# A change to a kernel

A Trainium2 kernel in raw Bass. Each change is traced through the code before it is run; then its result is given, and at the end why.

## The inputs

The reference program's inputs, by name, type and shape:

~~~text
x: float32 [1, 1024, 128]
ctx_1024: float32 [1, 6404, 128]
g_xattn: float32 [2]
g_ffn: float32 [2]
L0_xattn_Wq: float32 [128, 128]
L0_xattn_Wk: float32 [128, 128]
L0_xattn_Wv: float32 [128, 128]
L0_xattn_gru_wih: float32 [384, 128]
L0_xattn_gru_whh: float32 [384, 128]
L0_xattn_gru_bih: float32 [384]
L0_xattn_gru_bhh: float32 [384]
L0_xattn_slot_norm_w: float32 [128]
L0_xattn_input_norm_w: float32 [128]
L0_ffn_centroids: float32 [64, 128]
L0_ffn_expert_biases: float32 [64]
L0_ffn_Ws_up: float32 [128, 64]
L0_ffn_Ws_down: float32 [64, 128]
L0_ffn_W_up: float32 [64, 128, 64]
L0_ffn_W_down: float32 [64, 64, 128]
L1_xattn_Wq: float32 [128, 1024]
L1_xattn_Wkv: float32 [128, 2048]
L1_xattn_Wo: float32 [1024, 128]
L1_xattn_ln_g: float32 [128]
L1_xattn_ln_b: float32 [128]
L1_ffn_w_router: float32 [128, 8]
L1_ffn_w_gating: float32 [128, 8]
L1_ffn_w_gate: float32 [8, 128, 512]
L1_ffn_w_up: float32 [8, 128, 512]
L1_ffn_w_down: float32 [8, 512, 128]
~~~

## The kernel

This version passes the check below. Parts that the changes do not touch are left out, as marked.

~~~python
import math
import concourse.bass as bass
from concourse import mybir
from contextlib import ExitStack
FP32 = mybir.dt.float32
BF16 = mybir.dt.bfloat16
FP16 = mybir.dt.float16
ALU = mybir.AluOpType
ACT = mybir.ActivationFunctionType
AX = mybir.AxisListType
P = 128
D = 128
T = 1024
TT = T // P
M = 6404
GT = 4
G = -(-M // (P * GT))
MT = G * GT
MP = MT * P
FULL = M // P
TAIL = M - FULL * P
HEADS, DH = 16, 64
NITER = 3
SLOT_SCALE = D ** -0.5
HEAD_SCALE = DH ** -0.5
# ... lines 26 to 33 left out
CREDIT = 2
C_WIN, C_WSLOT, C_BIR, C_BIZ, C_BIN, C_BHR, C_BHZ, C_BHN, C_LNG, C_LNB = range(10)
def top(ap):
    return ap.bitcast(BF16).rearrange("p (n b) -> p b n", b=2)[:, 1, :]
def half(h):
    return slice(512 * h, 512 * h + 512)
def tile(i):
    return slice(P * i, P * i + P)
class Chain:
    def __init__(self, eng, sem, base=0):
        self.eng, self.sem, self.n = eng, sem, base
    def __call__(self, ins):
        self.n = self.n + 1
        ins.then_inc(self.sem, 1)
        self.eng.wait_ge(self.sem, self.n)
# ... lines 49 to 55 left out
def build(nc, x, ctx_rows, cols, gates, slot_w, cent_t, bias_e, wq1, wkv1, wo1, rout_w, ffn0_w, ffn1_w, out):
    with ExitStack() as stack:
# ... lines 58 to 66 left out
        k.ident_h = k.sb("ident_h", [P, P], FP16)
        k.mean_w = k.sb("mean_w", [P, P])
        k.zero_h = k.sb("zero_h", [P, 512], FP16)
# ... lines 70 to 79 left out
        k.e = k.sb("exps", [P, 2, T])
# ... lines 81 to 84 left out
        k.ps = stack.enter_context(nc.psum_tensor("ps", [P, 8, 512], FP32))
        with ExitStack() as l0:
# ... lines 87 to 91 left out
            with ExitStack() as at:
                slot_attention(k, at, slot_w)
# ... lines 94 to 114 left out
def prologue(k, scope, x, ctx_rows, cols, gates, cent_t, bias_e, rout_w):
    nc, ps = k.nc, k.ps
# ... lines 117 to 124 left out
    rn = k.sb("ctx_rn", [P, 2, GT, D], FP32, scope)
    ln = k.sb("ctx_ln", [P, 2, GT, D], FP32, scope)
# ... lines 127 to 135 left out
    def groups(eng, body):
        with eng.Fori(0, G // 2) as i:
            body(i * 2, 0)
            body(i * 2 + 1, 1)
        body(G - 1, 0)
    with nc.Block() as block:
        @block.sync
        def _(sp):
            body = ctx_rows[0, 0:FULL * P, :].rearrange("(j p) d -> p j d", p=P)
            last = ctx_rows[0, M - P:M, :]
# ... lines 146 to 148 left out
            for j in range(FULL, MT):
                sp.dma_start(rows[:, j, :], last).then_inc(ld_ctx[-1], 16)
# ... lines 151 to 155 left out
        def _(pool):
# ... lines 157 to 160 left out
            pool.tensor_copy(k.ident_h[:, :], k.ident[:, :]).then_inc(ready, 1)
# ... lines 162 to 166 left out
        def _(dve):
            chain = Chain(dve, d_ch)
            dve.memset(k.mean_w[:, :], 1.0 / D)
            dve.memset(k.zero_h[:, :], 0.0)
            dve.memset(k.eps5[:, :], 1e-5)
            chain(dve.memset(k.eps6[:, :], 1e-6))
            for c in range(MT // CH):
                dve.wait_ge(ld_ctx[c], 16 * (1 + (c == MT // CH - 1) * (MT - FULL)))
                with dve.Fori(CH * c, CH * c + CH) as j:
# ... lines 176 to 194 left out
            def rows_of(g, b):
                dve.wait_ge(pt_ready, g + 1)
                for u in range(GT):
                    j = g * GT + u
                    ins = dve.tensor_scalar(rn[:, b, u, :], rows[:, j, :], rms[:, bass.ds(j, 1)], None, ALU.mult)
                ins.then_inc(pn_ready, 1)
                dve.wait_ge(lt_ps, g + 1)
                for u in range(GT):
                    j = g * GT + u
                    ins = dve.tensor_scalar(ln[:, b, u, :], rows[:, j, :], lnr[:, bass.ds(j, 1)], lnm[:, bass.ds(j, 1)],
                                            ALU.mult, ALU.add)
                ins.then_inc(ln_ready, 1)
            def lows(g, b):
                dve.wait_ge(pth_done, g + 1)
                dve.tensor_tensor(k.ptl[:, bass.ds(g * 512, 512)], ps[:, b, :], k.pth[:, bass.ds(g * 512, 512)],
                                  ALU.subtract).then_inc(ptl_done, 1)
                dve.wait_ge(ch_done, g + 1)
                dve.tensor_tensor(k.cl[:, bass.ds(g * 512, 512)], lt[:, b, :], k.ch[:, bass.ds(g * 512, 512)],
                                  ALU.subtract).then_inc(cl_done, 1)
            rows_of(0, 0)
            with dve.Fori(0, G // 2) as i:
# ... lines 216 to 218 left out
            lows(G - 1, 0)
        @block.tensor
        def _(pe):
            pe.sem_inc(lt_ps, CREDIT)
            pe.sem_inc(pt_ready, CREDIT)
            pe.wait_ge(ready, 1)
            def turn(g, b):
                pe.wait_ge(pn_ready, g + 1)
                pe.wait_ge(ptl_done, g + 1)
                for u in range(GT):
# ... lines 229 to 232 left out
                for u in range(GT):
# ... lines 234 to 237 left out
        def _(act):
            act.sem_inc(lt_done, CREDIT)
            act.sem_inc(ptl_done, CREDIT)
            act.sem_inc(cl_done, CREDIT)
# ... lines 242 to 246 left out
            def split(g, b):
                for u in range(GT):
                    j = g * GT + u
                    act.activation(k.pn[:, j, 0:D], rows[:, j, :], ACT.Copy, scale=rms[:, bass.ds(j, 1)])
                act.wait_ge(pt_ready, g + 1 + CREDIT)
                act.activation(k.pth[:, bass.ds(g * 512, 512)], ps[:, b, :], ACT.Copy).then_inc(pth_done, 1)
                act.wait_ge(lt_ps, g + 1 + CREDIT)
                act.wait_ge(cl_done, g + 1)
                act.activation(lt[:, b, :], ps[:, 2 + b, :], ACT.Identity, bias=k.cols[:, C_LNB:C_LNB + 1],
                               scale=k.cols[:, C_LNG:C_LNG + 1]).then_inc(lt_done, 1)
                act.wait_ge(lt_done, g + 1 + CREDIT)
                act.activation(k.ch[:, bass.ds(g * 512, 512)], lt[:, b, :], ACT.Copy).then_inc(ch_done, 1)
# ... lines 259 to 264 left out
def norm_rows(k, scope, tag):
    nc, ps = k.nc, k.ps
# ... lines 267 to 270 left out
    with nc.Block() as block:
        @block.vector
        def _(dve):
# ... lines 274 to 286 left out
            for h in range(2):
                dve.wait_ge(hi_ready, h + 1)
                dve.tensor_tensor(k.xtl[:, half(h)], ps[:, h, :], k.xth[:, half(h)], ALU.subtract)
        @block.scalar
        def _(act):
            act.wait_ge(aggr_done, TT)
            act.activation(sd[:, 0, :], k.mv[:, :, 1], ACT.Sqrt, bias=k.eps5[:, :]).then_inc(sd_ready, 1)
            for h in range(2):
                act.wait_ge(turned, h + 1)
                act.activation(k.xt[:, half(h)], ps[:, h, :], ACT.Copy)
                act.activation(k.xth[:, half(h)], ps[:, h, :], ACT.Copy).then_inc(hi_ready, 1)
# ... lines 298 to 305 left out
    nc, ps = k.nc, k.ps
# ... lines 307 to 321 left out
def slot_attention(k, scope, slot_w):
    nc, ps = k.nc, k.ps
# ... lines 324 to 330 left out
    R = 4
# ... lines 332 to 335 left out
    nb = k.sb("slot_nb", [P, R, 1], FP32, scope)
# ... lines 337 to 343 left out
    s_ready, nb_ready, exp_done, el_ready, v_ready, pv_done, m_dve = (
# ... lines 345 to 347 left out
    acc = [ps[:, 4 + i // 3, (D + 1) * (i % 3):(D + 1) * (i % 3) + D + 1] for i in range(TT)]
    with nc.Block() as block:
# ... lines 350 to 354 left out
        def _(act):
            act.sem_inc(exp_done, CREDIT)
        @block.tensor
        def _(pe):
            pe.sem_inc(pv_done, R)
    with nc.Fori(0, NITER) as it:
        with nc.Block() as block:
            @block.scalar
            def _(act):
# ... lines 364 to 368 left out
                act.activation(t[2][:, :], t[1][:, :], ACT.Exp, scale=-0.5).then_inc(rs_ready, 1)
                for h in range(2):
                    act.wait_ge(q_ps, it * 2 + h + 1)
                    act.activation(t[1][:, half(h)], ps[:, 2 + h, :], ACT.Copy).then_inc(q_sb, 1)
                for h in range(2):
                    act.wait_ge(qf_ready, it * 2 + h + 1)
                    act.activation(qh[:, half(h)], t[0][:, half(h)], ACT.Copy).then_inc(qh_ready, 1)
            @block.vector
            def _(dve):
# ... lines 378 to 380 left out
                for h in range(2):
                    dve.wait_ge(qk_ps, it * 2 + h + 1)
                    dve.tensor_scalar(t[0][:, half(h)], ps[:, 4 + h, :], k.win_s[:, :], None,
                                      ALU.mult).then_inc(qf_ready, 1)
                for h in range(2):
                    dve.wait_ge(qh_ready, it * 2 + h + 1)
                    dve.tensor_tensor(ql[:, half(h)], t[0][:, half(h)], qh[:, half(h)], ALU.subtract)
            @block.tensor
            def _(pe):
                pe.wait_ge(sq_ready, it + 1)
                for h in range(2):
                    ins = pe.matmul(ps[:, h, :], k.mean_w[:, :], t[0][:, half(h)], start=True, stop=True)
                ins.then_inc(ss_ready, 1)
                pe.wait_ge(sn_ready, it + 1)
                for h in range(2):
                    pe.matmul(ps[:, 2 + h, :], wq, t[3][:, half(h)], start=True, stop=True).then_inc(q_ps, 1)
                for h in range(2):
                    pe.wait_ge(q_sb, it * 2 + h + 1)
                    pe.matmul(ps[:, 4 + h, :], wk, t[1][:, half(h)], start=True, stop=True).then_inc(qk_ps, 1)
        with nc.Block() as block:
            n0 = it * MT
            @block.tensor
            def _(pe):
                def scores(j, b):
                    pe.wait_ge(exp_done, n0 + j + 1)
                    cols_j = bass.ds(j * P, P)
                    for h in range(2):
                        pe.matmul(ps[:, 2 * b + h, :], k.pth[:, cols_j], qh[:, half(h)], start=True, stop=False)
                        pe.matmul(ps[:, 2 * b + h, :], k.pth[:, cols_j], ql[:, half(h)], start=False, stop=False)
                        ins = pe.matmul(ps[:, 2 * b + h, :], k.ptl[:, cols_j], qh[:, half(h)], start=False, stop=True)
                    ins.then_inc(s_ready, 1)
                def values(j, q):
                    pe.wait_ge(v_ready, n0 + j + 1)
                    pe.wait_ge(el_ready, n0 + j + 1)
                    for i in range(TT):
                        eh = top(e[:, q, tile(i)])
                        pe.matmul(acc[i], eh, vh[:, q, :], start=False, stop=False, skip_group_check=True)
                        pe.matmul(acc[i], eh, vl[:, q, :], start=False, stop=False, skip_group_check=True)
                        ins = pe.matmul(acc[i], el[:, q, tile(i)], vh[:, q, :], start=False, stop=False,
                                        skip_group_check=True)
                    ins.then_inc(pv_done, 1)
                for n in range(3):
                    pe.matmul(ps[:, 4 + n, :], k.zero_h[:, 0:P], k.zero_h[:, :], start=True, stop=False,
                              skip_group_check=True)
                for j in range(R - 1):
                    scores(j, j % 2)
                with pe.Fori(0, MT // R - 1) as i:
                    for q in range(R):
                        values(i * R + q, q)
                        scores(i * R + q + R - 1, (q + 1) % 2)
                for j in range(MT - R, MT):
                    values(j, j % R)
                    if j + R - 1 < MT:
                        scores(j + R - 1, (j + 1) % 2)
            @block.scalar
            def _(act):
                act.preload_act_table(ACT.Exp)
                with act.Fori(0, MT // R) as i:
                    for q in range(R):
# ... lines 440 to 442 left out
                        act.activation(e[:, q, :].rearrange("p (h n) -> p h n", h=2), ps[:, 2 * b:2 * b + 2, :],
                                       ACT.Exp, bias=nb[:, q, :], accum_out=sums[:, q, :]).then_inc(exp_done, 1)
            @block.gpsimd
            def _(pool):
                with pool.Fori(0, MT // R) as i:
                    for q in range(R):
                        pool.wait_ge(exp_done, n0 + i * R + q + 1 + CREDIT)
# ... lines 450 to 452 left out
            def _(dve):
                STEPS = 4
                def shift(j, q, n):
                    dve.wait_ge(s_ready, n0 + j + 1)
                    dve.tensor_reduce(mx[:, q, :], ps[:, 2 * (q % 2):2 * (q % 2) + 2, :], AX.XY, ALU.max).then_inc(m_dve, 1)
                    dve.wait_ge(m_dve, n + 1)
                    dve.tensor_scalar(nb[:, q, :], mx[:, q, :], -1.0, LIFT, ALU.mult, ALU.add).then_inc(nb_ready, 1)
                def scaled(j, q, n):
                    dve.wait_ge(exp_done, n0 + j + 1 + CREDIT)
# ... lines 462 to 472 left out
                with dve.Fori(0, MT // R - 1) as i:
# ... lines 474 to 483 left out
        with nc.Block() as block:
            r, z, hn_r, n_t, u_t = t[0], t[1], t[2], t[3], t[4]
            @block.vector
            def _(dve):
# ... lines 488 to 494 left out
                for i in range(TT):
                    dve.tensor_scalar(t[3][:, tile(i)], acc[i][:, 0:D], den[:, 1, i:i + 1], None,
# ... lines 497 to 509 left out
            def _(pe):
# ... lines 511 to 515 left out
                for h in range(2):
                    pe.wait_ge(ut_sb, it * 2 + h + 1)
                    pe.matmul(ps[:, 2 + h, :], wv, u_t[:, half(h)], start=True, stop=True).then_inc(up_ps, 1)
                pe.wait_ge(up_sb, it * 2 + 2)
                for h in range(2):
                    pe.matmul(ps[:, 4 + h, :], wih[2], t[2][:, half(h)], start=True, stop=True)
                    pe.matmul(ps[:, 6 + h, :], whh[2], slots[:, half(h)], start=True, stop=True)
                    for n in range(2):
                        pe.matmul(ps[:, 2 * n + h, :], wih[n], t[2][:, half(h)], start=True, stop=False)
                        ins = pe.matmul(ps[:, 2 * n + h, :], whh[n], slots[:, half(h)], start=False, stop=True)
                    ins.then_inc(gate_ps, 1)
            @block.scalar
            def _(act):
                for h in range(2):
                    act.wait_ge(ut_ps, it * 2 + h + 1)
                    act.activation(u_t[:, half(h)], ps[:, h, :], ACT.Copy,
                                   scale=k.cols[:, C_WIN:C_WIN + 1]).then_inc(ut_sb, 1)
                for h in range(2):
                    act.wait_ge(up_ps, it * 2 + h + 1)
                    act.activation(t[2][:, half(h)], ps[:, 2 + h, :], ACT.Copy).then_inc(up_sb, 1)
# ... lines 536 to 543 left out
def widen(k, scope, tag, cwt, weigh):
    nc, ps = k.nc, k.ps
    turned, hi_ready = k.sem(f"{tag}_turned"), k.sem(f"{tag}_hi")
    with nc.Block() as block:
# ... lines 548 to 553 left out
        def _(act):
            act.wait_ge(turned, 1)
            act.activation(cwt[:, 0, :].rearrange("p (h n) -> p h n", h=2), ps[:, 0:2, :], ACT.Copy).then_inc(hi_ready, 1)
# ... lines 557 to 561 left out
def top_experts(k, scope, cwt):
    nc, ps = k.nc, k.ps
# ... lines 564 to 571 left out
    with nc.Block() as block:
# ... lines 573 to 578 left out
        def _(act):
            act.wait_ge(d_ch, 1)
            act.activation(sig[:, :, :], aff, ACT.Exp, scale=-1.0).then_inc(e_ready, 1)
# ... lines 582 to 587 left out
        def _(dve):
# ... lines 589 to 602 left out
            chain(dve.tensor_reduce(total[:, 0, :], sig[:, :, :], AX.X, ALU.add))
# ... lines 604 to 609 left out
def soft_experts(k, scope, cwt):
    nc, ps = k.nc, k.ps
# ... lines 612 to 620 left out
    with nc.Block() as block:
# ... lines 622 to 628 left out
        def _(act):
            act.wait_ge(x_ready, 1)
            act.activation(prob[:, :, 0, :], logit[:, :, 0, :], ACT.Exp)
            act.activation(prob[:, :, 1, :], logit[:, :, 1, :], ACT.Exp, scale=10.0).then_inc(e_ready, 1)
# ... lines 633 to 636 left out
        def _(dve):
            chain = Chain(dve, d_ch)
            dve.wait_ge(lg_ready, 1)
            chain(dve.tensor_reduce(mx[:, :, :], lg, AX.X, ALU.max))
# ... lines 641 to 643 left out
            chain(dve.tensor_reduce(total[:, 0, :, :], prob[:, :, :, :], AX.X, ALU.add))
# ... lines 645 to 648 left out
            chain(dve.tensor_reduce(cs[:, 0, :], cw[:, :, :], AX.X, ALU.add))
# ... lines 650 to 655 left out
def experts(k, scope, tag, cwt, w_dram, gate):
    nc, ps = k.nc, k.ps
# ... lines 658 to 678 left out
    assert nch % STEP == 0
    with nc.Block() as block:
# ... lines 681 to 692 left out
        def _(pe):
            pe.sem_inc(down_done, CREDIT)
        @block.vector
        def _(dve):
            dve.sem_inc(a_ready, CREDIT)
    with nc.Block() as block:
        def bodies(eng, body):
            with eng.Fori(0, BODIES) as i:
# ... lines 701 to 703 left out
        def _(sp):
# ... lines 705 to 708 left out
            with sp.Fori(1, nch // RAW) as i:
                for r in range(RAW):
                    sp.wait_ge(wl_ready, (i - 1) * RAW + r + 1)
                    sp.dma_start(raw[:, r, :], w_dram[bass.ds(i * RAW + r, 1)].rearrange("c p n -> (c p) n")).then_inc(ld[r], 16)
# ... lines 713 to 718 left out
        def split_loop(eng, weights, halves):
# ... lines 720 to 722 left out
            with eng.Fori(0, n) as i:
# ... lines 724 to 739 left out
                    pool.wait_ge(down_done, n + 1)
                    pool.tensor_tensor(al[:, h, :], a[:, h, :], ah[:, h, :], ALU.subtract).then_inc(al_ready, 1)
            split_loop(pool, low, halves)
        @block.scalar
        def _(act):
            def high(c, r, loaded):
                act.wait_ge(ld[r], loaded)
                if not isinstance(c, int) or c >= AHEAD:
                    act.wait_ge(down_done, c * 2 - 2 * AHEAD)
                act.activation(wh[:, r, :], raw[:, r, :], ACT.Copy).then_inc(wh_ready, 1)
            def halves(c):
                for h in range(2):
                    n = c * 2 + h
                    act.wait_ge(up_ready, n + 1)
                    act.wait_ge(a_ready, n + 1)
                    act.activation(inner[:, h, :], ps[:, h, :], ACT.Silu).then_inc(in_ready, 1)
                for h in range(2):
                    n = c * 2 + h
                    act.wait_ge(a_ready, n + 1 + CREDIT)
                    act.wait_ge(down_done, n + 1)
                    act.activation(ah[:, h, :], a[:, h, :], ACT.Copy).then_inc(ah_ready, 1)
            act.preload_act_table(ACT.Silu)
            split_loop(act, high, halves)
            act.wait_ge(down_done, 2 * nch + CREDIT)
            act.activation(y[:, :].rearrange("p (h n) -> p h n", h=2), ps[:, 6:8, :], ACT.Copy)
        @block.vector
        def _(dve):
            def weigh(c, s):
                for h in range(2):
                    n = c * 2 + h
                    dve.wait_ge(in_ready, n + 1)
                    if gated:
                        dve.tensor_tensor(inner[:, h, :], inner[:, h, :], ps[:, 2 + h, :], ALU.mult).then_inc(m_ready, 1)
                        dve.wait_ge(m_ready, n + 1)
                    dve.wait_ge(down_done, n + 1)
                    dve.tensor_tensor(a[:, h, :], inner[:, h, :], ps[:, SPREAD + h, :], ALU.mult).then_inc(a_ready, 1)
            bodies(dve, weigh)
        @block.tensor
        def _(pe):
            def product(bank, w, h, first, last):
                b = w[0]
                pe.matmul(ps[:, bank, :], wh[:, b, w[1]], k.xth[:, half(h)], start=True, stop=False)
                pe.matmul(ps[:, bank, :], wh[:, b, w[1]], k.xtl[:, half(h)], start=False, stop=False)
                return pe.matmul(ps[:, bank, :], wl[:, b, w[1]], k.xth[:, half(h)], start=False, stop=True)
            def up(c, b, pick_at):
                pe.wait_ge(wl_ready, c + 1)
                for h in range(2):
                    pe.wait_ge(a_ready, c * 2 + h + 1)
                    for m in range(nw - 1):
                        product(2 * m + h, (b, slice(m * P, m * P + P)), h, True, True)
                    pe.matmul(ps[:, SPREAD + h, :], pick[:, pick_at, :], cwt[:, 0, half(h)], start=True, stop=False)
                    pe.matmul(ps[:, SPREAD + h, :], pick[:, pick_at, :], cwt[:, 1, half(h)], start=False,
                              stop=True).then_inc(up_ready, 1)
            def down(c, b):
                for h in range(2):
                    pe.wait_ge(al_ready, c * 2 + h + 1)
                    pe.matmul(ps[:, 6 + h, :], wh[:, b, down_w], ah[:, h, :], start=False, stop=False, skip_group_check=True)
                    pe.matmul(ps[:, 6 + h, :], wl[:, b, down_w], ah[:, h, :], start=False, stop=False, skip_group_check=True)
                    pe.matmul(ps[:, 6 + h, :], wh[:, b, down_w], al[:, h, :], start=False, stop=False,
                              skip_group_check=True).then_inc(down_done, 1)
            for h in range(2):
                pe.matmul(ps[:, 6 + h, :], k.zero_h[:, 0:P], k.zero_h[:, :], start=True, stop=False,
                          skip_group_check=True)
            def at(c):
                return c // CPE if gated else c
            up(0, 0, at(0))
            if gated:
                with pe.Fori(0, E1 - 1) as i:
                    for s in range(CPE):
                        up(i * CPE + s + 1, (s + 1) % RAW, i + (s + 1) // CPE)
                        down(i * CPE + s, s % RAW)
                for c in range(nch - CPE, nch - 1):
                    up(c + 1, (c + 1) % RAW, at(c + 1))
                    down(c, c % RAW)
            else:
                with pe.Fori(0, (nch - 1) // RAW) as i:
                    for s in range(RAW):
                        up(i * RAW + s + 1, (s + 1) % RAW, i * RAW + s + 1)
                        down(i * RAW + s, s % RAW)
            down(nch - 1, (nch - 1) % RAW)
# ... lines 820 to 827 stand in the diff
    LEAD = R - 1
    DVE_UNITS = [3, 7]
    POOL_UNITS = [u for u in range(GU) if u not in DVE_UNITS]
    ND = len(DVE_UNITS)
    LOW_LEAD = 2
    e = k.e[:, :, :].rearrange("p a (b n) -> p (a b) n", b=2)
    el = k.el[:, :, :].rearrange("p a (b n) -> p (a b) n", b=2)
    ka, kb = (k.sb(n, [P, 2, MP], FP16, scope) for n in ("keys_a", "keys_b"))
    v = k.sb("values", [P, 2, MT, 2 * DH + 1], FP16, scope)
    qa, qb = (k.sb(n, [P, 2, T], FP16, scope) for n in ("q_a", "q_b"))
    wqh, wql, wkh, wkl = (k.sb(n, [P, HEADS * P], FP16, scope) for n in ("wq_h", "wq_l", "wk_h", "wk_l"))
    wvh, wvl = (k.sb(n, [P, HEADS * DH], FP16, scope) for n in ("wv_h", "wv_l"))
    runmax = k.sb("run_max", [P, TT, G], FP32, scope)
    cmax = k.sb("c_max", [P, TT], FP32, scope)
# ... lines 842 to 848 stand in the diff
        with nc.Block() as block:
            @block.sync
            def _(sp):
                sp.dma_start(w[:, 0:HEADS * DH], wq1).then_inc(ld_w, 16)
                sp.dma_start(w[:, HEADS * DH:3 * HEADS * DH], wkv1).then_inc(ld_w, 16)
            @block.scalar
            def _(act):
                act.wait_ge(ld_w, 32)
                for n, hi in ((0, wqh), (1, wkh)):
                    src = w[:, n * HEADS * DH:(n + 1) * HEADS * DH].rearrange("p (h d) -> p h d", d=DH)
                    for s in range(2):
                        act.activation(hi[:, :].rearrange("p (h s d) -> p h s d", s=2, d=DH)[:, :, s, :], src,
                                       ACT.Copy).then_inc(h_ready, 1)
                act.activation(wvh[:, :], w[:, 2 * HEADS * DH:3 * HEADS * DH], ACT.Copy).then_inc(h_ready, 1)
            @block.vector
            def _(dve):
                dve.wait_ge(h_ready, 5)
                for n, hi, lo in ((0, wqh, wql), (1, wkh, wkl)):
                    src = w[:, n * HEADS * DH:(n + 1) * HEADS * DH].rearrange("p (h d) -> p h d", d=DH)
                    for s in range(2):
                        at = [x[:, :].rearrange("p (h s d) -> p h s d", s=2, d=DH)[:, :, s, :] for x in (lo, hi)]
                        dve.tensor_tensor(at[0], src, at[1], ALU.subtract)
                dve.tensor_tensor(wvl[:, :], w[:, 2 * HEADS * DH:3 * HEADS * DH], wvh[:, :], ALU.subtract)
                for b in range(2):
                    dve.tensor_copy(v[:, b, :, DH], k.mask[:, :])
                dve.wait_ge(w_ch, 2)
                for b in range(2):
                    dve.memset(kb[DH:DH + 1, b, :], 1.0)
            @block.gpsimd
            def _(pool):
                for b in range(2):
                    pool.memset(qb[DH:P, b, :], 0.0)
                    pool.memset(kb[DH:P, b, :], 0.0).then_inc(w_ch, 1)
                pool.wait_ge(w_ch, 2)
                pool.memset(cz[:, :, :], 0.0)
    side_ready, side_free, qc_ready, kh_ready, kb_ready, vh_ready, c_ready, cu_ready, c_dve = (
        k.sem(f"ap_{n}") for n in ("side_ready", "side_free", "qc", "kh", "kb", "vh", "c", "cu", "cdve"))
    s_ready, exp_done, pool_low, dve_low, pv_done, o_free, o_dve = (
        k.sem(f"am_{n}") for n in ("s", "exp", "pool_low", "dve_low", "pv", "o_free", "odve"))
    with nc.Block() as block:
        @block.scalar
        def _(act):
            act.sem_inc(exp_done, R)
        @block.tensor
        def _(pe):
# ... lines 894 to 909 stand in the diff
            with eng.Fori(0, HEADS // 2 - 1) as hp:
                run(hp * 2, 0, hp * 2 + 1, 1)
# ... lines 912 to 918 stand in the diff
        def maxima_of(u, last):
            if not last:
# ... lines 921 to 927 stand in the diff
                pe.wait_ge(side_free, n * USES + use + 1)
# ... lines 929 to 954 stand in the diff
                    pe.wait_ge(dve_low, h * (G * ND) + g * ND + DVE_UNITS.index(u) + 1)
                else:
                    pe.wait_ge(pool_low, h * (G * (GU - ND)) + g * (GU - ND) + POOL_UNITS.index(u) + 1)
                j = g * GT + u // 2
                for i in range(GT):
                    o = acc[:, u % 2, i, :]
                    eh = top(e[:, u % R, tile(i)])
                    pe.matmul(o, eh, v[:, hb, j, 0:DH + 1], start=False, stop=False, skip_group_check=True)
                    pe.matmul(o[:, 0:DH], eh, v[:, hb, j, DH + 1:2 * DH + 1], start=False, stop=False, skip_group_check=True)
                    ins = pe.matmul(o, el[:, u % R, tile(i)], v[:, hb, j, 0:DH + 1], start=False, stop=False,
                                    skip_group_check=True)
# ... lines 966 to 1053 stand in the diff
                        pool.tensor_tensor(el[:, u % R, :], e[:, u % R, :], top(e[:, u % R, :]),
                                           ALU.subtract).then_inc(pool_low, 1)
# ... lines 1056 to 1082 stand in the diff
                        dve.wait_ge(exp_done, h * UNITS + g * GU + w + 1 + R)
# ... lines 1084 to 1099 stand in the diff
                        rows = slice(MT - GT, MT)
# ... lines 1101 to 1108 stand in the diff
                    dve.reciprocal(rec[:, :, :], acc[:, :, :, DH]).then_inc(o_dve, 1)
                    dve.wait_ge(o_dve, h + 1)
                    for a in range(2):
                        ins = dve.tensor_tensor(att[:, a, :, bass.ds(h * DH, DH)], acc[:, a, :, 0:DH],
                                                rec[:, a, :].unsqueeze(2).to_broadcast([P, GT, DH]), ALU.mult)
                    ins.then_inc(o_free, 1)
            walk(dve, start, group, stop)
    output_projection(k, att, wo1)
def output_projection(k, att, wo1):
    nc, ps = k.nc, k.ps
    NCK = HEADS * DH // P
    wo = k.ch[:, 0:NCK * P * 2].bitcast(FP32).rearrange("p (c d) -> p c d", c=NCK)
    at = k.e
    ld, turned, copied, y_ready = (k.sem(f"wo_{n}") for n in ("ld", "turned", "copied", "y"))
    with nc.Block() as block:
        @block.sync
        def _(sp):
            sp.dma_start(wo, wo1.rearrange("(c p) d -> p c d", p=P)).then_inc(ld, 16)
        @block.tensor
        def _(pe):
            for n in range(2):
                pe.matmul(ps[:, 4 + n, :], k.zero_h[:, 0:P], k.zero_h[:, :], start=True, stop=False, skip_group_check=True)
            def turn(c):
                if c >= 2:
                    pe.wait_ge(copied, c - 1)
                for i in range(TT):
                    ins = pe.transpose(ps[:, 2 * (c % 2) + i // GT, tile(i % GT)], att[:, i // GT, i % GT, tile(c)], k.ident[:, :])
                ins.then_inc(turned, 1)
            turn(0)
            pe.wait_ge(ld, 16)
            for c in range(NCK):
                if c + 1 < NCK:
                    turn(c + 1)
                pe.wait_ge(copied, c + 1)
                for i in range(TT):
                    ins = pe.matmul(ps[:, 4 + i // GT, tile(i % GT)], at[:, c % 2, tile(i)], wo[:, c, :],
                                    start=False, stop=False, skip_group_check=True)
            ins.then_inc(y_ready, 1)
        @block.scalar
        def _(act):
            for c in range(NCK):
                act.wait_ge(turned, c + 1)
                b = c % 2
                act.activation(at[:, b, :].rearrange("p (h n) -> p h n", h=2), ps[:, 2 * b:2 * b + 2, :],
                               ACT.Copy).then_inc(copied, 1)
        @block.vector
        def _(dve):
            dve.wait_ge(y_ready, 1)
            rows = k.x[:, :, :].rearrange("p (a i) d -> p a (i d)", a=2)
            dve.scalar_tensor_tensor(out=rows, in0=ps[:, 4:6, :], scalar=k.tg[:, 2:3], in1=rows, op0=ALU.mult, op1=ALU.add)
def kernel(**inputs):
    import numpy as np
    import concourse.bacc as bacc
    from concourse import mybir as my
    from concourse.bass_utils import run_bass_kernel_spmd as run
    a = {n: np.asarray(v) for n, v in inputs.items()}
    f = np.float32
    x = np.ascontiguousarray(a["x"])
    bih, bhh = (a[f"L0_xattn_gru_{n}"].reshape(3, 128) for n in ("bih", "bhh"))
    arrays = {
        "x": x,
        "ctx": np.ascontiguousarray(a["ctx_1024"]),
        "cols": np.ascontiguousarray(np.stack(
            [a["L0_xattn_input_norm_w"], a["L0_xattn_slot_norm_w"], *bih, *bhh, a["L1_xattn_ln_g"], a["L1_xattn_ln_b"]], 1)),
        "gates": np.ascontiguousarray(np.broadcast_to(
            np.stack([a["g_xattn"], a["g_ffn"]], 1).reshape(1, 4), (128, 4))),
        "slot_w": np.ascontiguousarray(np.concatenate(
            [a["L0_xattn_Wq"].T, a["L0_xattn_Wk"], a["L0_xattn_Wv"].T, a["L0_xattn_gru_wih"].T, a["L0_xattn_gru_whh"].T], 1)),
        "cent_t": np.ascontiguousarray(a["L0_ffn_centroids"].T),
        "bias_e": np.ascontiguousarray(np.broadcast_to(a["L0_ffn_expert_biases"][None], (128, 64))),
        "wq1": np.ascontiguousarray(a["L1_xattn_Wq"]),
        "wkv1": np.ascontiguousarray(a["L1_xattn_Wkv"]),
        "wo1": np.ascontiguousarray(a["L1_xattn_Wo"]),
        "rout_w": np.ascontiguousarray(np.concatenate([a["L1_ffn_w_router"], a["L1_ffn_w_gating"]], 1)),
    }
    up = a["L0_ffn_W_up"].reshape(32, 2, 128, 64).transpose(0, 2, 1, 3).reshape(32, 128, 128)
    dn = a["L0_ffn_W_down"].reshape(32, 128, 128)
    w0 = np.zeros((33, 128, 256), f)
    w0[:32, :, :128], w0[:32, :, 128:] = up, dn
    w0[32, :, :64], w0[32, :64, 128:] = a["L0_ffn_Ws_up"], a["L0_ffn_Ws_down"]
# ... lines 1189 to 1199 left out
~~~

## The check

Each version is built for the chip and then run in the instruction-level simulator with its race detector on. The run must end, and the outputs must be finite and agree with the reference within bounds. A version can fail by a data race, a semaphore race, a deadlock, NaN or inf, wrong values, a read of memory that it has not written, or a refusal by the build. The simulator fills memory that was never written with NaN and refuses most reads of bytes that still belong to an earlier tile.

## Change 1, to the kernel above

~~~diff
--- before.py
+++ after.py
@@ -820,8 +820,12 @@
     residual(k, f"{tag}_res", y, gate)
 def cross_attention(k, scope, wq1, wkv1, wo1):
     nc, ps = k.nc, k.ps
+    NB = 3
+    O_BANK, SIDE_BANK = NB, NB + 2
     START, GUSES = 4, TT + 2
-    USES = START + G * TT + (G - 1) * 2 + 2
+    C_USE = START + G * TT + (G - 1) * 2
+    USES = -(-(C_USE + 2) // NB) * NB
+    assert (G - 1) % NB == 0
     GU = 2 * GT
     UNITS = G * GU
     R = 4
@@ -842,7 +846,7 @@
     cz = k.sb("c_spread", [P, TT, P], FP16, scope)
     rec = k.sb("o_rec", [P, 2, GT], FP32, scope)
     att = k.sb("att_rows", [P, 2, GT, HEADS * DH], FP32, scope)
-    acc = ps[:, 4:6, 0:GT * (DH + 1)].rearrange("p a (i d) -> p a i d", d=DH + 1)
+    acc = ps[:, O_BANK:O_BANK + 2, 0:GT * (DH + 1)].rearrange("p a (i d) -> p a i d", d=DH + 1)
     ld_w, h_ready, w_ch = k.sem("a1_ldw"), k.sem("a1_wh"), k.sem("a1_wch")
     with ExitStack() as ws:
         w = att[:, :, :, :].rearrange("p a i d -> p (a i d)")[:, 0:3 * HEADS * DH]
@@ -894,16 +898,17 @@
             pe.sem_inc(pv_done, R)
         @block.vector
         def _(dve):
-            dve.sem_inc(side_free, CREDIT)
+            dve.sem_inc(side_free, NB)
             dve.sem_inc(o_free, 1)
     with nc.Block() as block:
         def walk(eng, start, group, stop):
             def run(h, hb, n, nb):
                 if start:
                     start(h, hb, n, nb)
-                with eng.Fori(0, G - 1) as g:
-                    group(h, hb, n, nb, g, False)
-                group(h, hb, n, nb, G - 1, True)
+                with eng.Fori(0, (G - 1) // NB) as gs:
+                    for gi in range(NB):
+                        group(h, hb, n, nb, gs * NB + gi, gi, False)
+                group(h, hb, n, nb, G - 1, 0, True)
                 if stop:
                     stop(h, hb, n, nb)
             run(None, 1, 0, 0)
@@ -912,7 +917,7 @@
                 run(hp * 2 + 1, 1, hp * 2 + 2, 0)
             run(HEADS - 2, 0, HEADS - 1, 1)
             run(HEADS - 1, 1, None, 0)
-        Q_USE, K_USE, V_USE = 0, 2, 3
+        K_USE, Q_USE, V_USE = 0, 1, 3
         V_STEP, K_STEP = 2, 5
         USE_OF = {0: 0, 1: 1, 2: 3, 3: 4, 4: 5, 5: 7, 6: 8, 7: 9}
         GV_USE, GK_USE = 2, 6
@@ -921,7 +926,11 @@
                 return [(u, USE_OF[u])]
             return [(i, i) for i in (2 * u, 2 * u + 1) if i < TT]
         def bank(use):
-            return 6 + use % 2
+            return SIDE_BANK + use % NB
+        def group_bank(gi, use):
+            return bank(START + gi * GUSES + use)
+        def score_bank(gi, u):
+            return (gi * GU + u) % NB
         @block.tensor
         def _(pe):
             def side(n, use, products):
@@ -929,26 +938,26 @@
                 for o, l, r, first, last in products:
                     ins = pe.matmul(o, l, r, start=first, stop=last)
                 ins.then_inc(side_ready, 1)
-            def keys(n, g, use, parity):
+            def keys(n, g, use, at_bank):
                 at, cols_g = bass.ds(n * P, P), bass.ds(g * 512, 512)
-                o = ps[:, bank(parity), :]
+                o = ps[:, at_bank, :]
                 side(n, use, [(o, wkh[:, at], k.ch[:, cols_g], True, False),
                               (o, wkh[:, at], k.cl[:, cols_g], False, False),
                               (o, wkl[:, at], k.ch[:, cols_g], False, True)])
-            def vals(n, g, use, parity):
+            def vals(n, g, use, at_bank):
                 prods = []
                 for u in range(GT):
-                    o = ps[:, bank(parity), DH * u:DH * u + DH]
+                    o = ps[:, at_bank, DH * u:DH * u + DH]
                     rows, at = bass.ds(g * 512 + u * P, P), bass.ds(n * DH, DH)
                     prods += [(o, k.ch[:, rows], wvh[:, at], True, False),
                               (o, k.ch[:, rows], wvl[:, at], False, False),
                               (o, k.cl[:, rows], wvh[:, at], False, True)]
                 side(n, use, prods)
-            def scores(h, hb, g, u):
-                pe.wait_ge(exp_done, h * UNITS + g * GU + u + 1)
+            def scores(h, hb, g, u, b):
+                pe.wait_ge(exp_done, h * UNITS + g * GU + u + 1 + R - NB)
                 at = bass.ds(g * 512 + u // 2 * P, P)
-                pe.matmul(ps[:, u % R, :], ka[:, hb, at], qa[:, hb, half(u % 2)], start=True, stop=False)
-                pe.matmul(ps[:, u % R, :], kb[:, hb, at], qb[:, hb, half(u % 2)], start=False,
+                pe.matmul(ps[:, b, :], ka[:, hb, at], qa[:, hb, half(u % 2)], start=True, stop=False)
+                pe.matmul(ps[:, b, :], kb[:, hb, at], qb[:, hb, half(u % 2)], start=False,
                           stop=True).then_inc(s_ready, 1)
             def values(h, hb, g, u):
                 if u in DVE_UNITS:
@@ -966,88 +975,91 @@
                 ins.then_inc(pv_done, 1)
             def start(h, hb, n, nb):
                 if n is not None:
+                    keys(n, 0, K_USE, bank(K_USE))
                     at = bass.ds(n * P, P)
                     for c in range(2):
-                        o = ps[:, bank(c), :]
+                        o = ps[:, bank(Q_USE + c), :]
                         side(n, Q_USE + c, [(o, wqh[:, at], k.xth[:, half(c)], True, False),
                                             (o, wqh[:, at], k.xtl[:, half(c)], False, False),
                                             (o, wql[:, at], k.xth[:, half(c)], False, True)])
-                    keys(n, 0, K_USE, K_USE)
-                    vals(n, 0, V_USE, V_USE)
+                    vals(n, 0, V_USE, bank(V_USE))
                 if h is not None:
                     pe.wait_ge(o_free, h + 1)
                     for c in range(2):
-                        pe.matmul(ps[:, 4 + c, :], k.zero_h[:, 0:P], k.zero_h[:, :], start=True, stop=False,
+                        pe.matmul(ps[:, O_BANK + c, :], k.zero_h[:, 0:P], k.zero_h[:, :], start=True, stop=False,
                                   skip_group_check=True)
-            def group(h, hb, n, nb, g, last):
+            def group(h, hb, n, nb, g, gi, last):
                 for u in range(GU):
                     if h is not None and not (last and u + LEAD >= GU):
-                        scores(h, hb, g, u + LEAD)
+                        scores(h, hb, g, u + LEAD, score_bank(gi, u + LEAD))
                     if n is not None and not last and u == V_STEP:
-                        vals(n, g + 1, START + g * GUSES + GV_USE, GV_USE)
+                        vals(n, g + 1, START + g * GUSES + GV_USE, group_bank(gi, GV_USE))
                     if n is not None and not last and u == K_STEP:
-                        keys(n, g + 1, START + g * GUSES + GK_USE, GK_USE)
+                        keys(n, g + 1, START + g * GUSES + GK_USE, group_bank(gi, GK_USE))
                     if h is not None:
                         values(h, hb, g, u)
                     if n is not None:
                         for i, use in maxima_of(u, last):
-                            side(n, START + g * GUSES + use, [(ps[:, bank(use), :], qa[:, nb, tile(i)],
+                            side(n, START + g * GUSES + use, [(ps[:, group_bank(gi, use), :], qa[:, nb, tile(i)],
                                                                ka[:, nb, bass.ds(g * 512, 512)], True, True)])
                     if n is not None and last:
                         if u == GU - LEAD - 1:
                             pe.wait_ge(c_ready, n + 1)
                             for c in range(2):
-                                side(n, USES - 2 + c, [(ps[:, bank(c), tile(i)], cz[:, 4 * c + i, :],
-                                                        k.ident_h[:, :], True, True) for i in range(4)])
+                                side(n, C_USE + c, [(ps[:, bank(C_USE + c), tile(i)], cz[:, 4 * c + i, :],
+                                                     k.ident_h[:, :], True, True) for i in range(4)])
                         if u == GU - LEAD:
-                            pe.wait_ge(side_free, n * USES + USES + CREDIT)
+                            pe.wait_ge(side_free, n * USES + USES + NB)
                             pe.wait_ge(cu_ready, n + 1)
+                            pe.sem_inc(side_ready, USES - C_USE - 2)
                             pe.wait_ge(kb_ready, n * G + G)
+                            if h is not None:
+                                pe.wait_ge(exp_done, h * UNITS + UNITS + R)
                         if u >= GU - LEAD:
-                            scores(n, nb, 0, u + LEAD - GU)
+                            scores(n, nb, 0, u + LEAD - GU, score_bank(0, u + LEAD - GU))
             walk(pe, start, group, None)
         @block.scalar
         def _(act):
-            def keys(n, nb, g, use, parity):
+            def keys(n, nb, g, use, at_bank):
                 cols_g = bass.ds(g * 512, 512)
                 act.wait_ge(side_ready, n * USES + use + 1)
-                act.activation(ka[:, nb, cols_g], ps[:, bank(parity), :], ACT.Copy).then_inc(kh_ready, 1)
+                act.activation(ka[:, nb, cols_g], ps[:, at_bank, :], ACT.Copy).then_inc(kh_ready, 1)
                 act.wait_ge(kh_ready, n * G + g + 1)
                 act.activation(kb[0:DH, nb, cols_g], ka[0:DH, nb, cols_g], ACT.Copy).then_inc(kb_ready, 1)
-            def vals(n, nb, g, use, parity):
+            def vals(n, nb, g, use, at_bank):
                 act.wait_ge(side_ready, n * USES + use + 1)
                 act.activation(v[:, nb, bass.ds(g * GT, GT), 0:DH],
-                               ps[:, bank(parity), 0:GT * DH].rearrange("p (u d) -> p u d", d=DH),
+                               ps[:, at_bank, 0:GT * DH].rearrange("p (u d) -> p u d", d=DH),
                                ACT.Copy).then_inc(vh_ready, 1)
-            def exps(h, g, u):
+            def exps(h, g, u, b):
                 act.wait_ge(s_ready, h * UNITS + g * GU + u + 1)
                 act.wait_ge(pv_done, h * UNITS + g * GU + u + 1)
-                act.activation(e[:, u % R, :], ps[:, u % R, :], ACT.Exp).then_inc(exp_done, 1)
+                act.activation(e[:, u % R, :], ps[:, b, :], ACT.Exp).then_inc(exp_done, 1)
             def start(h, hb, n, nb):
                 if n is not None:
+                    keys(n, nb, 0, K_USE, bank(K_USE))
                     for c in range(2):
                         act.wait_ge(side_ready, n * USES + Q_USE + c + 1)
-                        act.activation(qa[:, nb, half(c)], ps[:, bank(c), :], ACT.Copy, scale=HEAD_SCALE).then_inc(qc_ready, 1)
-                    keys(n, nb, 0, K_USE, K_USE)
-                    vals(n, nb, 0, V_USE, V_USE)
-            def group(h, hb, n, nb, g, last):
+                        act.activation(qa[:, nb, half(c)], ps[:, bank(Q_USE + c), :], ACT.Copy, scale=HEAD_SCALE).then_inc(qc_ready, 1)
+                    vals(n, nb, 0, V_USE, bank(V_USE))
+            def group(h, hb, n, nb, g, gi, last):
                 for u in range(GU):
                     if h is not None and not (last and u + LEAD >= GU):
-                        exps(h, g, u + LEAD)
+                        exps(h, g, u + LEAD, score_bank(gi, u + LEAD))
                     if n is not None and not last and u == V_STEP:
-                        vals(n, nb, g + 1, START + g * GUSES + GV_USE, GV_USE)
+                        vals(n, nb, g + 1, START + g * GUSES + GV_USE, group_bank(gi, GV_USE))
                     if n is not None and not last and u == K_STEP:
-                        keys(n, nb, g + 1, START + g * GUSES + GK_USE, GK_USE)
+                        keys(n, nb, g + 1, START + g * GUSES + GK_USE, group_bank(gi, GK_USE))
                     if n is not None and last and u == GU - LEAD - 1:
-                        act.wait_ge(side_ready, n * USES + USES)
-                        act.activation(qb[DH:DH + 1, nb, half(1)], ps[DH:DH + 1, bank(1), :], ACT.Copy).then_inc(cu_ready, 1)
+                        act.wait_ge(side_ready, n * USES + C_USE + 2)
+                        act.activation(qb[DH:DH + 1, nb, half(1)], ps[DH:DH + 1, bank(C_USE + 1), :], ACT.Copy).then_inc(cu_ready, 1)
                     if n is not None and last and u >= GU - LEAD:
-                        exps(n, 0, u + LEAD - GU)
+                        exps(n, 0, u + LEAD - GU, score_bank(0, u + LEAD - GU))
             act.preload_act_table(ACT.Exp)
             walk(act, start, group, None)
         @block.gpsimd
         def _(pool):
-            def group(h, hb, n, nb, g, last):
+            def group(h, hb, n, nb, g, gi, last):
                 if h is not None:
                     for u in POOL_UNITS:
                         pool.wait_ge(exp_done, h * UNITS + g * GU + u + 1 + R)
@@ -1056,27 +1068,27 @@
             walk(pool, None, group, None)
         @block.vector
         def _(dve):
-            def low_values(n, nb, g, parity):
+            def low_values(n, nb, g, at_bank):
                 rows = bass.ds(g * GT, GT)
                 dve.wait_ge(vh_ready, n * G + g + 1)
                 dve.tensor_tensor(v[:, nb, rows, DH + 1:2 * DH + 1],
-                                  ps[:, bank(parity), 0:GT * DH].rearrange("p (u d) -> p u d", d=DH),
+                                  ps[:, at_bank, 0:GT * DH].rearrange("p (u d) -> p u d", d=DH),
                                   v[:, nb, rows, 0:DH], ALU.subtract).then_inc(side_free, 1)
-            def low_keys(n, nb, g, parity):
+            def low_keys(n, nb, g, at_bank):
                 cols_g = bass.ds(g * 512, 512)
                 dve.wait_ge(kh_ready, n * G + g + 1)
-                dve.tensor_tensor(ka[DH:P, nb, cols_g], ps[DH:P, bank(parity), :], ka[DH:P, nb, cols_g],
+                dve.tensor_tensor(ka[DH:P, nb, cols_g], ps[DH:P, at_bank, :], ka[DH:P, nb, cols_g],
                                   ALU.subtract).then_inc(side_free, 1)
             def start(h, hb, n, nb):
                 if n is not None:
+                    low_keys(n, nb, 0, bank(K_USE))
                     for c in range(2):
                         dve.wait_ge(qc_ready, n * 2 + c + 1)
-                        dve.scalar_tensor_tensor(out=qb[0:DH, nb, half(c)], in0=ps[0:DH, bank(c), :], scalar=HEAD_SCALE,
+                        dve.scalar_tensor_tensor(out=qb[0:DH, nb, half(c)], in0=ps[0:DH, bank(Q_USE + c), :], scalar=HEAD_SCALE,
                                                  in1=qa[0:DH, nb, half(c)], op0=ALU.mult,
                                                  op1=ALU.subtract).then_inc(side_free, 1)
-                    low_keys(n, nb, 0, K_USE)
-                    low_values(n, nb, 0, V_USE)
-            def group(h, hb, n, nb, g, last):
+                    low_values(n, nb, 0, bank(V_USE))
+            def group(h, hb, n, nb, g, gi, last):
                 for u in range(GU):
                     if h is not None and (u + LOW_LEAD) % GU in DVE_UNITS and u + LOW_LEAD < GU:
                         w = u + LOW_LEAD
@@ -1084,16 +1096,16 @@
                         dve.tensor_tensor(el[:, w % R, :], e[:, w % R, :], top(e[:, w % R, :]),
                                           ALU.subtract).then_inc(dve_low, 1)
                     if n is not None and not last and u == V_STEP:
-                        low_values(n, nb, g + 1, GV_USE)
+                        low_values(n, nb, g + 1, group_bank(gi, GV_USE))
                     if n is not None and not last and u == K_STEP:
-                        low_keys(n, nb, g + 1, GK_USE)
+                        low_keys(n, nb, g + 1, group_bank(gi, GK_USE))
                     if n is not None:
                         for i, use in maxima_of(u, last):
                             dve.wait_ge(side_ready, n * USES + START + g * GUSES + use + 1)
-                            dve.tensor_reduce(runmax[:, i, bass.ds(g, 1)], ps[:, bank(use), :], AX.X,
+                            dve.tensor_reduce(runmax[:, i, bass.ds(g, 1)], ps[:, group_bank(gi, use), :], AX.X,
                                               ALU.max).then_inc(side_free, 1)
                     if n is not None and last and u == TT // 2 - 1:
-                        dve.wait_ge(side_free, n * USES + USES - 2 + CREDIT)
+                        dve.wait_ge(side_free, n * USES + C_USE + NB)
                         dve.tensor_reduce(cmax[:, :], runmax[:, :, :], AX.X, ALU.max).then_inc(c_dve, 1)
                         dve.wait_ge(c_dve, n + 1)
                         dve.tensor_scalar(cz[:, :, DH], cmax[:, :], -1.0, LIFT, ALU.mult, ALU.add).then_inc(c_ready, 1)
@@ -1101,8 +1113,9 @@
                         dve.tensor_tensor(v[:, nb, rows, :], v[:, nb, rows, :],
                                           k.mask[:, rows].unsqueeze(2).to_broadcast([P, GT, 2 * DH + 1]), ALU.mult)
                     if n is not None and last and u == GU - LEAD:
-                        dve.wait_ge(side_ready, n * USES + USES - 1)
-                        dve.tensor_copy(qb[DH:DH + 1, nb, half(0)], ps[DH:DH + 1, bank(0), :]).then_inc(side_free, 2)
+                        dve.wait_ge(side_ready, n * USES + C_USE + 1)
+                        dve.tensor_copy(qb[DH:DH + 1, nb, half(0)],
+                                        ps[DH:DH + 1, bank(C_USE), :]).then_inc(side_free, USES - C_USE)
             def stop(h, hb, n, nb):
                 if h is not None:
                     dve.wait_ge(pv_done, h * UNITS + UNITS + R)
~~~

### Trace

1. Hunks in order.
- Constants: NB=3, O_BANK=3, SIDE_BANK=5, C_USE, and USES rounded up to a multiple of NB.
- `acc` moves from banks 4-5 to 3-4.
- The `side_free` credit goes from 2 to 3.
- `walk` unrolls three groups per trip and passes `gi`.
- K_USE becomes 0 and Q_USE 1. `bank`, `group_bank` and `score_bank` are defined.
- PE: keys, vals and scores take a bank. The `exp_done` wait is shifted, start puts keys first, and the last group gains `sem_inc(side_ready, ...)` and an `exp_done` wait.
- ACT: the same banks and order; the c-row wait becomes C_USE+2.
- Pool: signature only.
- DVE: the same banks and order, with the final `side_free` increment USES-C_USE.

2. Numbers. G = ceil(6404/512) = 13, so (G-1)%3 = 0 and the loop has 4 trips. C_USE = 4+104+24 = 132, and USES = ceil(134/3)*3 = 135. The pad is USES-C_USE-2 = 1. UNITS = 104. Banks: scores 0-2, acc 3-4, side 5-7. This fills eight banks without overlap. acc takes 4*65 = 260 fp32 of each bank, under 512.

3. Does `group_bank(gi, use)` equal the bank of the real use? The real use is 4+(3gs+gi)*10+use, and 30gs is a multiple of 3. In the last group, g=12 adds 120, also a multiple of 3, and gi=0 is passed. The head offset n*135 is divisible by 3. First trip: use 4 goes to bank 6. Middle, g=5 (gi=2): real use 54 goes to bank 5; 4+20 = 24 gives 5 too. C uses 132 and 133 go to banks 5 and 6 on every engine. They agree.

4. Does the count free a bank before its rewrite? `side` waits for n*USES+use+1 with 3 given beforehand, so uses through use-3 are released, exactly the previous user of that bank. Release order on DVE: V at u=2 (use 2) before maximum use 3, K at u=5 (use 6) before 7. In start it is K, Q0, Q1, V, matching 0..3. ACT also reads the V, K and Q banks, but DVE waits on `vh_ready`, `kh_ready` or `qc_ready` before its own read and release, so neither a same-bank read pair nor an early rewrite is possible.

5. One more credit weakens data ordering: does the first maximum still see its keys? Use 4 waits for `side_free` 135n+5, hence uses 0 and 1 released. Use 0 is now K, so `low_keys` has written `ka[DH:P]`. Use 1 is Q half 0, whose release follows `qc_ready`, so `qa` tile 0 is written. Tiles 1-3 are also in half 0. Tile 4 is use 4+5 = 9, which needs uses through 6, so Q half 1 (use 2) is done. With the old order K would have been missing; the swap `K_USE, Q_USE, V_USE = 0, 1, 3` closes this.

6. Middle groups: keys for g+1 are relative use 6, and the first maximum of g+1 is relative use 10, which needs release through 7. Covered, also from g=11 to g=12.

7. Score banks. Unit 8g+u: 24gs is a multiple of 3, and 96 for the last group is too, so `(gi*8+u)%3` is the true unit modulo 3 within a head. `u+LEAD` up to 10 keeps this, and PE and ACT pass equal arguments. `scores` waits for h*104+unit+1+1 with initial 4, so exps through unit-3 are done. Unit 3 needs 5: exp 0 done, bank 0. Correct.

8. Head boundary: 104%3 = 2, so the last units 101, 102, 103 lie in banks 2, 0, 1, while the new head starts at 0, 1, 2. The ordinary wait for new unit 0 demands only through 101, but bank 0 held 102. Is that a race? The new line `pe.wait_ge(exp_done, h * UNITS + UNITS + R)` stands at u=5 before the first such score and demands all 104 exps. Closed. For h None nothing precedes: thresholds 2, 3, 4 against 4.

9. Can that wait hang? Unit 103 is scored at u=4. Its exp waits for `pv_done` h*104+104, that is 100 values with 4 given beforehand. PE has issued 102 by the wait (101 at u=5). ACT issues exp 103 at u=4 before its c-row wait. PE issues the c-row products at the same u=4, after `c_ready`. The values at u=5 need exp 101 and its low part, both independent of the new wait. No cycle. Later, exp of new unit 2 needs values through old 102, issued by PE at u=6.

10. Tail counts, n=0. `side_free`: 3+132 = 135 after the maxima, equal to the DVE wait C_USE+NB. The c-row sides need 133 and 134, and both hold. DVE waits for `side_ready` 133, copies, and adds 3, reaching 138. PE waits for USES+NB = 138 and for `cu_ready`. The next head's use 0 needs 136 and use 2 needs 138; use 3 needs 139, after `low_keys`. Correct.

11. `pe.sem_inc(side_ready, 1)` runs on the sequencer, which the Trainium skill, PSUM page, says does not wait for engine instructions to complete. Could it overtake a matmul's increment and satisfy a wait falsely? PE has waited for `cu_ready`, and ACT gives that only after `side_ready` 134, so all 134 matmul increments have landed. DVE's 133 wait is also passed, by the `side_free` wait. The next waits ask at least 136, which needs the next head's key product. Values matmuls do not touch this semaphore. The increment makes 135 exactly, so n*USES stays aligned.

12. Buffers `ka`, `qa`, `qb`, `v` at `nb`: their previous readers are head h-1 products, issued on PE before the new side products. PE matmuls complete in program order (the Trainium skill, tensor engine page), so `side_ready` implies those reads ended, with keys first as well. `cz` is rewritten only after the previous c-row products were seen via `side_ready`. DVE releases V before the last scores, and the mask multiply precedes the final copy on the FIFO.

13. acc: the zero matmuls on banks 3-4 wait for `o_free` h+1, given by DVE after reading `acc`. Both use O_BANK. Side banks 5-7 and score banks 0-2 are never touched by it. The later projection follows the block.

14. Legality: operand partitions stay 0, 64 and 64:65, each PSUM output stays in one bank, and no SBUF grows. `then_inc(side_free, 3)` has the form of the earlier 2. `gs * NB + gi` is an affine register expression. The unrolling makes more distinct wait expressions, with register use that cannot be formed from the print.

15. Weighing: banks, counts and order all close. The riskiest access is the new head's score unit 0 writing bank 0 after unit 102, closed by the full `exp_done` wait; next is the first maximum reading `ka`, closed by K_USE=0. A residual risk is register pressure at the build. The forecast is a pass.

Verdict before the run: it passes the check (chance of passing: 90 in 100).

### Result

The version passed the check.

## Why change 1 passed

A near version failed with a semaphore race:

~~~text
SemaphoreRace: DVE (I-10613) waits for semaphore $203 ap_side_ready >= 133, which can be met by PE (I-3233) (incremented it to 133) and also by PE (I-3239) (incremented it to 135): on hardware the wait may pass after either.
~~~

From that version to this one:

~~~diff
--- before.py
+++ after.py
@@ -1009,8 +1009,8 @@
                                 side(n, C_USE + c, [(ps[:, bank(C_USE + c), tile(i)], cz[:, 4 * c + i, :],
                                                      k.ident_h[:, :], True, True) for i in range(4)])
-                            pe.sem_inc(side_ready, USES - C_USE - 2)
                         if u == GU - LEAD:
                             pe.wait_ge(side_free, n * USES + USES + NB)
                             pe.wait_ge(cu_ready, n + 1)
+                            pe.sem_inc(side_ready, USES - C_USE - 2)
                             pe.wait_ge(kb_ready, n * G + G)
                             if h is not None:
~~~

The riskiest place is the padding of `side_ready`. `C_USE` is 132 and `USES` is 135, so two c-row products bring the count to 134 and `pe.sem_inc(side_ready, USES - C_USE - 2)` adds the last 1.

In the near version that increment directly follows the c-row products. The message says that DVE's wait for 133 can be met by PE I-3233 (to 133) or by PE I-3239 (to 135). I-3239 is the bare `sem_inc`, since the c-row products bring the count only to 134 and the padding alone makes it 135. The rule comes from two sources. The message faults a wait that can also be met by an increment it did not count, where that increment is ordered neither after the wait nor after the increments that the wait counted. The Trainium skill's PSUM page says that a sequencer instruction waits only for earlier instructions to be dispatched. The bare increment could thus stand in for a product's own, and DVE could copy bank 5 too early (chip effect not run).

Here two waits precede it. `pe.wait_ge(side_free, n * USES + USES + NB)` asks 138 for n = 0, reached only by DVE's copy, which follows its wait for 133. `pe.wait_ge(cu_ready, n + 1)` follows ACT's wait for `C_USE + 2` = 134. Both readers have therefore passed before the padding, and the next head's first wait is for 136, after another product.

The trace in hindsight. The forecast was right. Step 11 decided it: it asked whether the bare increment could overtake a product's, and closed this with `cu_ready` for ACT's 134 and `side_free` for DVE's 133. The near run confirms that this was a real risk. Step 15 did not rank it: it named the score bank and the first maximum as the riskiest accesses and left the padding out. Step 10's counts of 135, 138, 136 and 139 recount correctly. The result settles step 14's open doubt about register pressure at the build. Step 14 could not form that count from the print. The simulator pass leaves chip behaviour not run.

To carry over. When a bare `sem_inc` pads a semaphore that matmuls also increment, check that the issuing engine first waits for proof, for each reader's wait on the earlier counts, either that the reader has passed it or that the increments it counts have landed.
